# A change to a kernel

A Trainium2 kernel in Tile for eight cores. Each change is traced through the code before it is run; then its result is given, and at the end why.

## The inputs

From the reference program:

~~~python
kernel_name = 'mk_recurrent_d1_jaxref_r8_dbb3de'
_drawn_inputs = setup_float32
def setup_float32(seed: int=0):
    np.random.seed(seed)
    _w = jnp.asarray
    def _L0_attn_setup():
        import jax, jax.numpy as jnp
        import numpy as np
        D_MODEL, NUM_HEADS, D_HEAD, SEQ, BATCH = (128, 16, 64, 512, 1)
        key = jax.random.key(0)
        ks = jax.random.split(key, 5)
        scale = 1.0 / np.sqrt(D_MODEL)
        x = jax.random.normal(ks[0], (BATCH, SEQ, D_MODEL), dtype=jnp.float32)
        W_K = jax.random.normal(ks[1], (NUM_HEADS, D_HEAD, D_MODEL), dtype=jnp.float32) * scale
        W_Q = jax.random.normal(ks[2], (NUM_HEADS, D_HEAD, D_MODEL), dtype=jnp.float32) * scale
        W_V = jax.random.normal(ks[3], (NUM_HEADS, D_HEAD, D_MODEL), dtype=jnp.float32) * scale
        W_O = jax.random.normal(ks[4], (D_MODEL, NUM_HEADS * D_HEAD), dtype=jnp.float32) * scale
        return {'x': x, 'W_K': W_K, 'W_Q': W_Q, 'W_V': W_V, 'W_O': W_O}
    _L0_attn_in = _L0_attn_setup()
    def _L0_ffn_setup():
        import jax, jax.numpy as jnp
        import numpy as np
        HIDDEN = 128
        INTER = 512
        key = jax.random.key(0)
        k1, k2, k3, k4, k5 = jax.random.split(key, 5)
        hidden_states = jax.random.normal(k1, (4, 256, HIDDEN), dtype=jnp.float32)
        W1 = jax.random.normal(k2, (HIDDEN, INTER), dtype=jnp.float32) * (1.0 / np.sqrt(HIDDEN))
        b1 = jax.random.normal(k3, (INTER,), dtype=jnp.float32) * 0.02
        W2 = jax.random.normal(k4, (INTER, HIDDEN), dtype=jnp.float32) * (1.0 / np.sqrt(INTER))
        b2 = jax.random.normal(k5, (HIDDEN,), dtype=jnp.float32) * 0.02
        return {'hidden_states': hidden_states, 'W1': W1, 'b1': b1, 'W2': W2, 'b2': b2}
    _L0_ffn_in = _L0_ffn_setup()
    _d = {'L0_attn_x': _L0_attn_in['x'], 'L0_attn_W_K': _L0_attn_in['W_K'], 'L0_attn_W_Q': _L0_attn_in['W_Q'], 'L0_attn_W_V': _L0_attn_in['W_V'], 'L0_attn_W_O': _L0_attn_in['W_O'], 'L0_ffn_W1': _L0_ffn_in['W1'], 'L0_ffn_b1': _L0_ffn_in['b1'], 'L0_ffn_W2': _L0_ffn_in['W2'], 'L0_ffn_b2': _L0_ffn_in['b2']}
    _x0 = _d['L0_attn_x']
    _d['L0_attn_x'] = jax.random.normal(jax.random.fold_in(jax.random.key(0), 1), (4, 1024, 128), dtype=_x0.dtype)
    del _x0
    return _d
def setup_float32(seed=0):
    import zlib
    import numpy as np
    out = dict(_drawn_inputs(seed))
    spreads = {}
    factors = {'L0_ffn_b1': 8.0, 'L0_ffn_b2': 8.0}
    for name, (base, spread) in spreads.items():
        noise = np.random.default_rng([zlib.crc32(name.encode()), seed]).standard_normal(out[name].shape)
        drawn = base * np.exp(spread * noise) if base else spread * noise
        out[name] = jnp.asarray(drawn.astype(out[name].dtype))
    for name, factor in factors.items():
        out[name] = (out[name] * factor).astype(out[name].dtype)
    return out
def setup_inputs():
    return {k: jnp.asarray(v).astype(jnp.bfloat16) for k, v in setup_float32(0).items()}
~~~

## The kernel

This version passes the check below.

~~~python
import concourse.bass as bass
from concourse import mybir
from concourse.masks import make_identity
BF = mybir.dt.bfloat16
F32 = mybir.dt.float32
ACTF = mybir.ActivationFunctionType
ALU = mybir.AluOpType
ET = mybir.EngineType
def input_shard_spec():
    return {
        "L0_attn_x": (("core_a", "core_b"), None, None),
        "L0_attn_W_K": ("hbm", None, None),
        "L0_attn_W_Q": ("hbm", None, None),
        "L0_attn_W_V": ("hbm", None, None),
        "L0_attn_W_O": (None, "hbm"),
    }
def kernel(tc, ins, outs):
    nc = tc.nc
    x, out = ins["L0_attn_x"], outs[0]
    psum = bass.MemoryType.PSUM
    with (
        tc.tile_pool(name="const", bufs=1) as cp,
        tc.tile_pool(name="work", bufs=2) as wp,
        tc.tile_pool(name="pt", bufs=8) as ptp,
        tc.tile_pool(name="ps_s", bufs=3, space=psum) as ps_s,
        tc.tile_pool(name="ps_z", bufs=1, space=psum) as ps_z,
        tc.tile_pool(name="ps_m", bufs=1, space=psum) as ps_m,
        tc.manual_schedule(engines={ET.PE, ET.Activation, ET.DVE}),
    ):
        xs = cp.tile([128, 4, 2, 128], BF, name="xs")
        xv = x[0].rearrange("(j p t) d -> p j t d", p=128, t=2)
        nc.sync.dma_start(out=xs[:, 0], in_=xv[:, 0])
        wq = cp.tile([128, 4, 128], BF, name="wq")
        wk = cp.tile([128, 4, 128], BF, name="wk")
        wv = cp.tile([128, 4, 128], BF, name="wv")
        wo = cp.tile([128, 4, 128], BF, name="wo")
        def wview(w):
            return w[:, :, :].rearrange("n h d -> (n h) d").rearrange("(p c) d -> p c d", p=128)
        nc.gpsimd.dma_start(out=wk[:], in_=wview(ins["L0_attn_W_K"]))
        nc.sync.dma_start(out=wq[:], in_=wview(ins["L0_attn_W_Q"]))
        for j in range(1, 4):
            nc.sync.dma_start(out=xs[:, j], in_=xv[:, j])
        nc.sync.dma_start(out=wv[:], in_=wview(ins["L0_attn_W_V"]))
        w1 = cp.tile([128, 4, 128], BF, name="w1")
        nc.sync.dma_start(out=w1[:], in_=ins["L0_ffn_W1"][:, :].rearrange("h (c i) -> h c i", c=4))
        b1 = cp.tile([128, 4], BF, name="b1")
        b2 = cp.tile([128, 128], BF, name="b2")
        with nc.allow_non_contiguous_dma("small bias loads"):
            nc.sync.dma_start(out=b1[:], in_=ins["L0_ffn_b1"][:].rearrange("(c i) -> i c", c=4))
            nc.sync.dma_start(out=b2[:], in_=ins["L0_ffn_b2"][:].partition_broadcast(128))
        w2 = cp.tile([128, 4, 128], BF, name="w2")
        nc.sync.dma_start(out=w2[:], in_=ins["L0_ffn_W2"][:, :].rearrange("(c i) h -> i c h", c=4))
        nc.sync.dma_start(out=wo[:], in_=ins["L0_attn_W_O"][:, :].rearrange("d (c f) -> d c f", c=4))
        eps = cp.tile([128, 1], F32, name="eps")
        nc.vector.memset(eps[:], 1e-5)
        ident = cp.tile([128, 128], BF, name="ident")
        make_identity(nc, ident[:])
        va = cp.tile([128, 8, 8, 65], BF, name="va")
        nc.gpsimd.memset(va[:, :, :, 64:65], 1.0)
        mv = cp.tile([128, 4, 2, 2], F32, name="mv")
        std = cp.tile([128, 4, 2], F32, name="std")
        rstd = cp.tile([128, 4, 2], F32, name="rstd")
        xn = cp.tile([128, 4, 2, 128], BF, name="xn")
        xh = cp.tile([128, 4, 2, 128], F32, name="xh")
        def ln_stat(j):
            sts = []
            for t in range(2):
                st = wp.tile([128, 6], F32, name="st", bufs=8)
                nc.vector.bn_stats(out=st[:], in_=xs[:, j, t])
                sts.append(st)
            for t in range(2):
                nc.vector.bn_aggr(out=mv[:, j, t], in_=sts[t][:])
        def ln_std(a, b):
            nc.scalar.activation(std[:, a:b], mv[:, a:b, :, 1], ACTF.Sqrt, bias=eps[:])
        def ln_rstd(a, b):
            nc.vector.reciprocal(rstd[:, a:b], std[:, a:b])
        def ln_norm(j, eng):
            for t in range(2):
                eng.tensor_scalar(
                    out=xn[:, j, t], in0=xs[:, j, t], scalar1=mv[:, j, t, 0:1], scalar2=rstd[:, j, t : t + 1],
                    op0=ALU.subtract, op1=ALU.mult,
                )
        wqT = cp.tile([128, 512], BF, name="wqT")
        wkT = cp.tile([128, 512], BF, name="wkT")
        wvT = cp.tile([128, 512], BF, name="wvT")
        woT = cp.tile([128, 4, 128], BF, name="woT")
        def wtrans(src, dst, scale=1.0, engine="act", il=True):
            p = ps_s.tile([128, 4, 128], BF, name="wtp", tag="s")
            for c in range(4):
                nc.tensor.transpose(p[:, c], src[:, c], ident[:])
            d = dst.rearrange("d (p c) -> d c p", c=4) if il else dst.rearrange("d (c p) -> d c p", c=4)
            if engine == "act":
                nc.scalar.activation(d, p[:], ACTF.Copy, scale=scale)
            else:
                nc.vector.tensor_scalar(out=d, in0=p[:], scalar1=scale, scalar2=None, op0=ALU.mult)
        xnT = cp.tile([128, 1024], BF, name="xnT")
        kq = cp.tile([128, 4, 2, 1024], BF, name="kq")
        def evict(engine, dst, src):
            if engine == "act":
                nc.scalar.copy(dst, src)
            else:
                nc.vector.tensor_copy(dst, src)
        def xtrans(jj):
            p = ps_m.tile([128, 2, 128], BF, name="xtp", tag="m")
            for t in range(2):
                nc.tensor.transpose(p[:, t], xn[:, jj, t], ident[:])
            nc.vector.tensor_copy(
                xnT[:, jj * 256 : jj * 256 + 256].rearrange("d (p t) -> d t p", t=2), p[:]
            )
        def kqproj(cs, jj, engine="dve"):
            p = ps_s.tile([128, len(cs), 2, 256], F32, name="kqp", tag="s")
            cols = slice(jj * 256, jj * 256 + 256)
            for i, c in enumerate(cs):
                for k, w in enumerate((wkT, wqT)):
                    nc.tensor.matmul(p[:, i, k], w[:, c * 128 : c * 128 + 128], xnT[:, cols], start=True, stop=True)
            evict(engine, kq[:, cs[0] : cs[-1] + 1, :, cols], p[:])
        def vproj(jj, engine="dve"):
            p = ps_s.tile([128, 2, 8, 64], F32, name="vp", tag="s")
            for t in range(2):
                kt = 2 * jj + t
                nc.tensor.matmul(p[:, t].rearrange("p h e -> p (h e)"), xnT[:, kt * 128 : kt * 128 + 128], wvT[:], start=True, stop=True)
            evict(engine, va[:, 2 * jj : 2 * jj + 2, :, 0:64], p[:])
        hT = cp.tile([128, 4, 1024], BF, name="hT")
        g = cp.tile([128, 4, 2, 128], F32, name="g")
        def ffn_h(jj):
            p = ps_s.tile([128, 4, 256], F32, name="hp", tag="s")
            cols = slice(jj * 256, jj * 256 + 256)
            for k in range(4):
                nc.tensor.matmul(p[:, k], w1[:, k], xnT[:, cols], start=True, stop=True)
            for k in range(4):
                nc.vector.tensor_scalar(
                    out=hT[:, k, cols], in0=p[:, k], scalar1=b1[:, k : k + 1], scalar2=0.0,
                    op0=ALU.add, op1=ALU.max,
                )
        def ffn_y(jj):
            p = ps_m.tile([128, 2, 128], F32, name="yp", tag="m")
            for t in range(2):
                for k in range(4):
                    hv = hT[:, k, jj * 256 : jj * 256 + 256].rearrange("i (p t) -> i t p", t=2)
                    nc.tensor.matmul(p[:, t], hv[:, t], w2[:, k], start=(k == 0), stop=(k == 3))
            y = wp.tile([128, 2, 128], F32, name="y")
            nc.vector.tensor_tensor(out=y[:], in0=p[:], in1=b2[:].unsqueeze(1).to_broadcast([128, 2, 128]), op=ALU.add)
            th = wp.tile([128, 2, 128], F32, name="th")
            nc.scalar.activation(th[:], y[:], ACTF.Tanh, scale=0.5)
            yt = wp.tile([128, 2, 128], F32, name="yt")
            nc.gpsimd.tensor_tensor(out=yt[:], in0=th[:], in1=y[:], op=ALU.mult)
            nc.gpsimd.tensor_tensor(out=g[:, jj], in0=yt[:], in1=y[:], op=ALU.add)
            ydone.add(jj)
        ydone = set()
        units = []
        for jj in range(4):
            for c in range(4):
                units.append((jj, c, [2 * jj, 2 * jj + 1], True))
                for k in range(0, 2 * jj, 2):
                    units.append((jj, c, [k, k + 1], False))
        pts = {}
        def scores(u):
            jj, c, kts, diag = units[u]
            p = ps_s.tile([128, 2, 512], F32, name="sp", tag="s")
            for i, kt in enumerate(kts):
                q0 = 128 if (diag and i == 1) else 0
                n = 256 - q0
                for hh in range(2):
                    rows = slice(hh * 64, hh * 64 + 64)
                    nc.tensor.matmul(
                        p[:, hh, i * 256 : i * 256 + n],
                        kq[rows, c, 0, kt * 128 : kt * 128 + 128],
                        kq[rows, c, 1, jj * 256 + q0 : jj * 256 + 256],
                        start=(i == 0), stop=(i == 1), skip_group_check=True,
                    )
            pt = ptp.tile([128, 2, 512], BF, name="pt")
            w = 384 if diag else 512
            nc.scalar.activation(pt[:, :, 0:w], p[:, :, 0:w], ACTF.Exp, scale=0.125)
            if diag:
                v = pt[:].rearrange("p h (s q) -> p h s q", s=2)[:, :, :, 0:128]
                nc.gpsimd.affine_select(
                    out=v, in_=v, pattern=[[0, 2], [0, 2], [1, 128]], compare_op=ALU.is_ge, fill=0.0,
                    base=0, channel_multiplier=-1,
                )
            pts[u] = pt
        zps = {}
        zTs = {}
        rden = cp.tile([128, 64], F32, name="rden")
        def av(u):
            jj, c, kts, diag = units[u]
            first = diag
            last = u + 1 == len(units) or units[u + 1][3]
            if first:
                zps[jj, c] = ps_z.tile([128, 2, 2, 65], F32, name="zp", tag="z")
            z = zps[jj, c]
            pt = pts.pop(u)
            st = first
            for i, kt in enumerate(kts):
                for hh in range(2):
                    for t in range(2):
                        if diag and i == 1:
                            if t == 0:
                                continue
                            lhs = pt[:, hh, 256:384]
                        else:
                            lhs = pt[:, hh, i * 256 + t * 128 : i * 256 + t * 128 + 128]
                        nc.tensor.matmul(
                            z[:, t, hh], lhs, va[:, kt, 2 * c + hh], start=st, stop=last and i == 1,
                            skip_group_check=True,
                        )
                        st = False
            if last:
                zfin(jj, c)
        def zfin(jj, c):
            z = zps.pop((jj, c))
            r = rden[:, (jj * 4 + c) * 4 : (jj * 4 + c) * 4 + 4]
            nc.vector.reciprocal(r.rearrange("p (t h) -> p t h", t=2), z[:, :, :, 64])
            zs = wp.tile([128, 2, 2, 64], BF, name="zs", bufs=5)
            nc.vector.tensor_tensor(
                out=zs[:], in0=z[:, :, :, 0:64],
                in1=r.rearrange("p (t h) -> p t h", t=2).unsqueeze(3).to_broadcast([128, 2, 2, 64]), op=ALU.mult,
            )
            zTs[jj, c] = zs
        zTt = {}
        def ztrans(jj, c):
            zs = zTs.pop((jj, c))
            p = ps_m.tile([128, 256], BF, name="ztp", tag="m")
            for t in range(2):
                nc.tensor.transpose(p[:, t * 128 : t * 128 + 128], zs[:, t].rearrange("p h e -> p (h e)"), ident[:])
            zt = wp.tile([128, 256], BF, name="zt", bufs=8)
            nc.vector.tensor_copy(zt[:], p[:])
            zTt[jj, c] = zt
        def outproj(jj):
            last = jj == 3
            p = ps_m.tile([128, 2, 128], F32, name="op", tag="m")
            for t in range(2):
                for c in range(4):
                    zv = zTt[jj, c][:].rearrange("f (p t) -> f t p", t=2)
                    nc.tensor.matmul(p[:, t], zv[:, t], woT[:, c], start=(c == 0), stop=(c == 3))
            sg = wp.tile([128, 2, 128], F32, name="sg")
            nc.vector.tensor_tensor(out=sg[:], in0=p[:], in1=g[:, jj], op=ALU.mult)
            mine = wp.tile([128, 256], BF, name="mine", bufs=4)
            (nc.vector if last else nc.gpsimd).tensor_tensor(
                out=mine[:].rearrange("p (t d) -> p t d", t=2), in0=sg[:], in1=xh[:, jj], op=ALU.add
            )
            every = wp.tile([128, 8, 256], BF, name="every", bufs=4)
            with tc.collective(replica_groups=[list(range(8))], shared_outs=[every[:]], sems=1) as cc:
                (recv,) = cc.sems
                inc = cc.remote_dma_broadcast_einops(every[:], mine[:], remote_sem=recv, repeat="R p f -> S p R f")
                cc.wait_inc(recv, inc, acquire=[every[:]])
            ob = wp.tile([128, 4, 256], BF, name="ob", bufs=4)
            ev = every[:].rearrange("p (b h) f -> p b h f", h=2)
            ov = out[:, jj * 256 : jj * 256 + 256, :].rearrange("b (p t) d -> p b (t d)", t=2)
            hs = (slice(0, 2), slice(2, 4)) if last else (slice(0, 4),)
            for h in hs:
                (nc.vector if last else nc.gpsimd).tensor_tensor(out=ob[:, h], in0=ev[:, h, 0], in1=ev[:, h, 1], op=ALU.add)
                nc.sync.dma_start(out=ov[:, h], in_=ob[:, h])
        ln_stat(0)
        ln_std(0, 1)
        ln_stat(1)
        ln_rstd(0, 1)
        ln_norm(0, nc.vector)
        wtrans(wk, wkT[:])
        wtrans(wq, wqT[:])
        ln_stat(2)
        ln_stat(3)
        ln_std(1, 4)
        xtrans(0)
        ln_rstd(1, 4)
        kqproj([0, 1], 0)
        for j in range(1, 4):
            ln_norm(j, nc.gpsimd)
        nc.gpsimd.tensor_scalar(out=xh[:], in0=xs[:], scalar1=0.5, scalar2=0.0, op0=ALU.mult, op1=ALU.add)
        n = len(units)
        nvis = n // 2
        vis_block = [units[2 * v][0] for v in range(nvis)]
        fill = {
            0: [lambda: kqproj([2, 3], 0), lambda: xtrans(1), lambda: kqproj([0, 1], 1), lambda: kqproj([2, 3], 1)],
            1: [
                lambda: vproj(1), lambda: xtrans(2), lambda: ffn_h(0), lambda: kqproj([0, 1], 2),
                lambda: kqproj([2, 3], 2), lambda: ffn_y(0), lambda: vproj(2),
            ],
            2: [
                lambda: ffn_h(1), lambda: xtrans(3), lambda: ffn_h(2), lambda: ffn_y(1), lambda: kqproj([0, 1], 3),
                lambda: kqproj([2, 3], 3), lambda: vproj(3), lambda: ffn_y(2), lambda: ffn_h(3),
            ],
            3: [lambda: ffn_y(3)],
        }
        def take(v):
            if v >= nvis:
                return []
            jj = vis_block[v]
            left = sum(1 for w in range(v, nvis) if vis_block[w] == jj)
            k = -(-len(fill[jj]) // left)
            todo, fill[jj] = fill[jj][:k], fill[jj][k:]
            return todo
        pend_z, want = [], []
        for v in range(nvis + 1):
            if v < nvis:
                scores(2 * v)
                scores(2 * v + 1)
            if v == 0:
                wtrans(wv, wvT[:])
                vproj(0, "act")
            zdone = []
            tr = take(v)
            for i in (2 * v - 2, 2 * v - 1):
                if i >= 0:
                    av(i)
                    if i + 1 == n or units[i + 1][3]:
                        zdone.append(units[i][:2])
                if tr:
                    tr.pop(0)()
            for f in tr:
                f()
            for jc in pend_z:
                if jc == (0, 0):
                    wtrans(wo, woT[:].rearrange("p c f -> p (c f)"), scale=0.5, engine="dve", il=False)
                ztrans(*jc)
                if jc[1] == 3:
                    want.append(jc[0])
            pend_z = zdone
            while want and want[0] in ydone:
                outproj(want.pop(0))
        for jc in pend_z:
            ztrans(*jc)
            if jc[1] == 3:
                outproj(jc[0])
~~~

## The check

Each version is built for the chip and then run in the instruction-level simulator with its race detector on. The run must end, and the outputs must be finite and agree with the reference within bounds. A version can fail by a data race, a semaphore race, a deadlock, NaN or inf, wrong values, a read of memory that it has not written, or a refusal by the build. The simulator fills memory that was never written with NaN and refuses most reads of bytes that still belong to an earlier tile. Tile gives a tile its slot at its first write; tiles of one tag take their slots in the order in which the code first writes them, while other ready work may be reordered; a deadlock over slots is found when the kernel is built. The race detector takes semaphore waits and drains, with what follows from them, as order. Queue order serves between TensorE's matmuls and transposes, except in the row-tile case below; on another engine it does not order a compute instruction's write after an earlier compute instruction's read, whatever the distance. It also counts as data races, when nothing orders them, two engines on one PSUM bank and 32-partition quadrant, reads included; two matmuls from different row tiles of one tiling mode into one bank and quadrant; and two Pool instructions in which different Q7 cores both read or both write the same 16 partitions, the cores being counted from each operand's start partition. A wait on an engine's compute instruction covers its earlier compute instructions. Most reads of SBUF or PSUM bytes last written under another tensor's name are refused, padding included.

## Change 1, to the kernel above

~~~diff
--- before.py
+++ after.py
@@ -21,7 +21,7 @@
     with (
         tc.tile_pool(name="const", bufs=1) as cp,
         tc.tile_pool(name="work", bufs=2) as wp,
-        tc.tile_pool(name="pt", bufs=8) as ptp,
+        tc.tile_pool(name="pt", bufs=14) as ptp,
         tc.tile_pool(name="ps_s", bufs=3, space=psum) as ps_s,
         tc.tile_pool(name="ps_z", bufs=1, space=psum) as ps_z,
         tc.tile_pool(name="ps_m", bufs=1, space=psum) as ps_m,
@@ -29,36 +29,44 @@
     ):
         xs = cp.tile([128, 4, 2, 128], BF, name="xs")
         xv = x[0].rearrange("(j p t) d -> p j t d", p=128, t=2)
-        nc.sync.dma_start(out=xs[:, 0], in_=xv[:, 0])
         wq = cp.tile([128, 4, 128], BF, name="wq")
         wk = cp.tile([128, 4, 128], BF, name="wk")
         wv = cp.tile([128, 4, 128], BF, name="wv")
         wo = cp.tile([128, 4, 128], BF, name="wo")
-        def wview(w):
-            return w[:, :, :].rearrange("n h d -> (n h) d").rearrange("(p c) d -> p c d", p=128)
-        nc.gpsimd.dma_start(out=wk[:], in_=wview(ins["L0_attn_W_K"]))
-        nc.sync.dma_start(out=wq[:], in_=wview(ins["L0_attn_W_Q"]))
-        for j in range(1, 4):
-            nc.sync.dma_start(out=xs[:, j], in_=xv[:, j])
-        nc.sync.dma_start(out=wv[:], in_=wview(ins["L0_attn_W_V"]))
         w1 = cp.tile([128, 4, 128], BF, name="w1")
-        nc.sync.dma_start(out=w1[:], in_=ins["L0_ffn_W1"][:, :].rearrange("h (c i) -> h c i", c=4))
+        w2 = cp.tile([128, 4, 128], BF, name="w2")
         b1 = cp.tile([128, 4], BF, name="b1")
         b2 = cp.tile([128, 128], BF, name="b2")
+        def wview(name):
+            return ins[name][:, :, :].rearrange("n h d -> (n h) d").rearrange("(c p) d -> p c d", p=128)
+        wkv, wqv, wvv = wview("L0_attn_W_K"), wview("L0_attn_W_Q"), wview("L0_attn_W_V")
+        nc.sync.dma_start(out=xs[:, 0], in_=xv[:, 0])
+        nc.sync.dma_start(out=wk[:, 0], in_=wkv[:, 0])
+        nc.sync.dma_start(out=wq[:, 0], in_=wqv[:, 0])
+        nc.sync.dma_start(out=xs[:, 1], in_=xv[:, 1])
+        nc.sync.dma_start(out=wv[:, 0], in_=wvv[:, 0])
+        nc.sync.dma_start(out=xs[:, 2], in_=xv[:, 2])
+        nc.sync.dma_start(out=xs[:, 3], in_=xv[:, 3])
+        for w, v in ((wk, wkv), (wq, wqv), (wv, wvv)):
+            nc.sync.dma_start(out=w[:, 1:4], in_=v[:, 1:4])
+        nc.sync.dma_start(out=w1[:], in_=ins["L0_ffn_W1"][:, :].rearrange("h (c i) -> h c i", c=4))
         with nc.allow_non_contiguous_dma("small bias loads"):
             nc.sync.dma_start(out=b1[:], in_=ins["L0_ffn_b1"][:].rearrange("(c i) -> i c", c=4))
             nc.sync.dma_start(out=b2[:], in_=ins["L0_ffn_b2"][:].partition_broadcast(128))
-        w2 = cp.tile([128, 4, 128], BF, name="w2")
         nc.sync.dma_start(out=w2[:], in_=ins["L0_ffn_W2"][:, :].rearrange("(c i) h -> i c h", c=4))
         nc.sync.dma_start(out=wo[:], in_=ins["L0_attn_W_O"][:, :].rearrange("d (c f) -> d c f", c=4))
-        eps = cp.tile([128, 1], F32, name="eps")
-        nc.vector.memset(eps[:], 1e-5)
+        nc.scalar.preload_act_table_set("exp_and_others")
+        wz = cp.tile([128, 512], BF, name="wz")
+        nc.vector.memset(wz[:], 0.0)
         ident = cp.tile([128, 128], BF, name="ident")
         make_identity(nc, ident[:])
         va = cp.tile([128, 8, 8, 65], BF, name="va")
         nc.gpsimd.memset(va[:, :, :, 64:65], 1.0)
         mv = cp.tile([128, 4, 2, 2], F32, name="mv")
-        std = cp.tile([128, 4, 2], F32, name="std")
+        vpe = cp.tile([128, 4, 2], F32, name="vpe")
+        cst = cp.tile([128, 2, 4, 2], F32, name="cst")
+        nc.gpsimd.memset(cst[:, 0], 1e-5)
+        nc.gpsimd.memset(cst[:, 1], -0.5)
         rstd = cp.tile([128, 4, 2], F32, name="rstd")
         xn = cp.tile([128, 4, 2, 128], BF, name="xn")
         xh = cp.tile([128, 4, 2, 128], F32, name="xh")
@@ -70,36 +78,40 @@
                 sts.append(st)
             for t in range(2):
                 nc.vector.bn_aggr(out=mv[:, j, t], in_=sts[t][:])
-        def ln_std(a, b):
-            nc.scalar.activation(std[:, a:b], mv[:, a:b, :, 1], ACTF.Sqrt, bias=eps[:])
         def ln_rstd(a, b):
-            nc.vector.reciprocal(rstd[:, a:b], std[:, a:b])
+            nc.gpsimd.tensor_tensor(out=vpe[:, a:b], in0=mv[:, a:b, :, 1], in1=cst[:, 0, a:b], op=ALU.add)
+            nc.gpsimd.tensor_tensor(out=rstd[:, a:b], in0=vpe[:, a:b], in1=cst[:, 1, a:b], op=ALU.pow)
         def ln_norm(j, eng):
             for t in range(2):
                 eng.tensor_scalar(
                     out=xn[:, j, t], in0=xs[:, j, t], scalar1=mv[:, j, t, 0:1], scalar2=rstd[:, j, t : t + 1],
                     op0=ALU.subtract, op1=ALU.mult,
                 )
-        wqT = cp.tile([128, 512], BF, name="wqT")
-        wkT = cp.tile([128, 512], BF, name="wkT")
-        wvT = cp.tile([128, 512], BF, name="wvT")
+        wkT = cp.tile([128, 4, 128], BF, name="wkT")
+        wqT = cp.tile([128, 4, 128], BF, name="wqT")
+        wvT = cp.tile([128, 4, 128], BF, name="wvT")
         woT = cp.tile([128, 4, 128], BF, name="woT")
-        def wtrans(src, dst, scale=1.0, engine="act", il=True):
-            p = ps_s.tile([128, 4, 128], BF, name="wtp", tag="s")
-            for c in range(4):
-                nc.tensor.transpose(p[:, c], src[:, c], ident[:])
-            d = dst.rearrange("d (p c) -> d c p", c=4) if il else dst.rearrange("d (c p) -> d c p", c=4)
-            if engine == "act":
-                nc.scalar.activation(d, p[:], ACTF.Copy, scale=scale)
-            else:
-                nc.vector.tensor_scalar(out=d, in0=p[:], scalar1=scale, scalar2=None, op0=ALU.mult)
-        xnT = cp.tile([128, 1024], BF, name="xnT")
-        kq = cp.tile([128, 4, 2, 1024], BF, name="kq")
         def evict(engine, dst, src):
             if engine == "act":
                 nc.scalar.copy(dst, src)
             else:
                 nc.vector.tensor_copy(dst, src)
+        def wtrans(jobs):
+            n = sum(b - a for _, _, a, b, _, _ in jobs)
+            p = ps_s.tile([128, n, 128], BF, name="wtp", tag="s")
+            o = 0
+            for src, dst, a, b, scale, engine in jobs:
+                for c in range(a, b):
+                    nc.tensor.transpose(p[:, o + c - a], src[:, c], ident[:])
+                if engine == "act":
+                    nc.scalar.activation(dst[:, a:b], p[:, o : o + b - a], ACTF.Copy, scale=scale)
+                else:
+                    nc.vector.tensor_scalar(
+                        out=dst[:, a:b], in0=p[:, o : o + b - a], scalar1=scale, scalar2=None, op0=ALU.mult
+                    )
+                o += b - a
+        xnT = cp.tile([128, 1024], BF, name="xnT")
+        kq = cp.tile([128, 4, 2, 1024], BF, name="kq")
         def xtrans(jj):
             p = ps_m.tile([128, 2, 128], BF, name="xtp", tag="m")
             for t in range(2):
@@ -107,26 +119,46 @@
             nc.vector.tensor_copy(
                 xnT[:, jj * 256 : jj * 256 + 256].rearrange("d (p t) -> d t p", t=2), p[:]
             )
-        def kqproj(cs, jj, engine="dve"):
-            p = ps_s.tile([128, len(cs), 2, 256], F32, name="kqp", tag="s")
+        def kq0(jj, e1, e2):
+            p = ps_s.tile([128, 2, 256], F32, name="kq0p", tag="s")
             cols = slice(jj * 256, jj * 256 + 256)
-            for i, c in enumerate(cs):
-                for k, w in enumerate((wkT, wqT)):
-                    nc.tensor.matmul(p[:, i, k], w[:, c * 128 : c * 128 + 128], xnT[:, cols], start=True, stop=True)
-            evict(engine, kq[:, cs[0] : cs[-1] + 1, :, cols], p[:])
-        def vproj(jj, engine="dve"):
-            p = ps_s.tile([128, 2, 8, 64], F32, name="vp", tag="s")
+            for k, w in enumerate((wkT, wqT)):
+                nc.tensor.matmul(p[:, k], w[:, 0], xnT[:, cols], start=(k == 0), stop=(k == 1), skip_group_check=True)
+            if e1 == e2:
+                evict(e1, kq[:, 0, :, cols], p[:])
+            else:
+                evict(e1, kq[:, 0, 0, cols], p[:, 0])
+                evict(e2, kq[:, 0, 1, cols], p[:, 1])
+        def v0(jj, engine):
+            p = ps_m.tile([128, 2, 128], F32, name="v0p", tag="m")
             for t in range(2):
                 kt = 2 * jj + t
-                nc.tensor.matmul(p[:, t].rearrange("p h e -> p (h e)"), xnT[:, kt * 128 : kt * 128 + 128], wvT[:], start=True, stop=True)
-            evict(engine, va[:, 2 * jj : 2 * jj + 2, :, 0:64], p[:])
+                nc.tensor.matmul(
+                    p[:, t], xnT[:, kt * 128 : kt * 128 + 128], wvT[:, 0],
+                    start=(t == 0), stop=(t == 1), skip_group_check=True,
+                )
+            evict(engine, va[:, 2 * jj : 2 * jj + 2, 0:2, 0:64], p[:].rearrange("p t (h e) -> p t h e", h=2))
+        def kqproj(c, half, engine="dve"):
+            p = ps_s.tile([128, 2, 512], F32, name="kqp", tag="s")
+            cols = slice(half * 512, half * 512 + 512)
+            for k, w in enumerate((wkT, wqT)):
+                nc.tensor.matmul(p[:, k], w[:, c], xnT[:, cols], start=True, stop=True)
+            evict(engine, kq[:, c, :, cols], p[:])
+        def vproj(c, engine="dve"):
+            p = ps_s.tile([128, 8, 128], F32, name="vp", tag="s")
+            for kt in range(8):
+                nc.tensor.matmul(
+                    p[:, kt], xnT[:, kt * 128 : kt * 128 + 128], wvT[:, c],
+                    start=(kt % 4 == 0), stop=(kt % 4 == 3), skip_group_check=True,
+                )
+            evict(engine, va[:, :, 2 * c : 2 * c + 2, 0:64], p[:].rearrange("p k (h e) -> p k h e", h=2))
         hT = cp.tile([128, 4, 1024], BF, name="hT")
         g = cp.tile([128, 4, 2, 128], F32, name="g")
         def ffn_h(jj):
             p = ps_s.tile([128, 4, 256], F32, name="hp", tag="s")
             cols = slice(jj * 256, jj * 256 + 256)
             for k in range(4):
-                nc.tensor.matmul(p[:, k], w1[:, k], xnT[:, cols], start=True, stop=True)
+                nc.tensor.matmul(p[:, k], w1[:, k], xnT[:, cols], start=(k % 2 == 0), stop=(k % 2 == 1), skip_group_check=True)
             for k in range(4):
                 nc.vector.tensor_scalar(
                     out=hT[:, k, cols], in0=p[:, k], scalar1=b1[:, k : k + 1], scalar2=0.0,
@@ -145,25 +177,36 @@
             yt = wp.tile([128, 2, 128], F32, name="yt")
             nc.gpsimd.tensor_tensor(out=yt[:], in0=th[:], in1=y[:], op=ALU.mult)
             nc.gpsimd.tensor_tensor(out=g[:, jj], in0=yt[:], in1=y[:], op=ALU.add)
-            ydone.add(jj)
-        ydone = set()
         units = []
-        for jj in range(4):
-            for c in range(4):
+        for c in range(3):
+            for jj in range(4):
                 units.append((jj, c, [2 * jj, 2 * jj + 1], True))
                 for k in range(0, 2 * jj, 2):
                     units.append((jj, c, [k, k + 1], False))
+        for jj in range(4):
+            units.append((jj, 3, [2 * jj, 2 * jj + 1], True))
+        for jj in range(4):
+            for k in range(0, 2 * jj, 2):
+                units.append((jj, 3, [k, k + 1], False))
+        n = len(units)
+        avseq = []
+        for c in range(4):
+            for jj in range(4):
+                grp = [u for u in range(n) if units[u][0] == jj and units[u][1] == c]
+                grp = grp[1:] + grp[:1] if c < 3 else grp
+                for i, u in enumerate(grp):
+                    avseq.append((u, i == 0, i == len(grp) - 1))
         pts = {}
         def scores(u):
             jj, c, kts, diag = units[u]
             p = ps_s.tile([128, 2, 512], F32, name="sp", tag="s")
             for i, kt in enumerate(kts):
                 q0 = 128 if (diag and i == 1) else 0
-                n = 256 - q0
+                w = 256 - q0
                 for hh in range(2):
                     rows = slice(hh * 64, hh * 64 + 64)
                     nc.tensor.matmul(
-                        p[:, hh, i * 256 : i * 256 + n],
+                        p[:, hh, i * 256 : i * 256 + w],
                         kq[rows, c, 0, kt * 128 : kt * 128 + 128],
                         kq[rows, c, 1, jj * 256 + q0 : jj * 256 + 256],
                         start=(i == 0), stop=(i == 1), skip_group_check=True,
@@ -178,16 +221,15 @@
                     base=0, channel_multiplier=-1,
                 )
             pts[u] = pt
-        zps = {}
-        zTs = {}
-        rden = cp.tile([128, 64], F32, name="rden")
-        def av(u):
+        cur = {}
+        rden = cp.tile([128, 4, 4, 2, 2], F32, name="rden")
+        zsb = {}
+        ztb = {}
+        def av(u, first, last):
             jj, c, kts, diag = units[u]
-            first = diag
-            last = u + 1 == len(units) or units[u + 1][3]
             if first:
-                zps[jj, c] = ps_z.tile([128, 2, 2, 65], F32, name="zp", tag="z")
-            z = zps[jj, c]
+                cur["z"] = ps_z.tile([128, 2, 2, 65], F32, name="zp", tag="z")
+            z = cur["z"]
             pt = pts.pop(u)
             st = first
             for i, kt in enumerate(kts):
@@ -205,32 +247,27 @@
                         )
                         st = False
             if last:
-                zfin(jj, c)
-        def zfin(jj, c):
-            z = zps.pop((jj, c))
-            r = rden[:, (jj * 4 + c) * 4 : (jj * 4 + c) * 4 + 4]
-            nc.vector.reciprocal(r.rearrange("p (t h) -> p t h", t=2), z[:, :, :, 64])
-            zs = wp.tile([128, 2, 2, 64], BF, name="zs", bufs=5)
-            nc.vector.tensor_tensor(
-                out=zs[:], in0=z[:, :, :, 0:64],
-                in1=r.rearrange("p (t h) -> p t h", t=2).unsqueeze(3).to_broadcast([128, 2, 2, 64]), op=ALU.mult,
-            )
-            zTs[jj, c] = zs
-        zTt = {}
-        def ztrans(jj, c):
-            zs = zTs.pop((jj, c))
-            p = ps_m.tile([128, 256], BF, name="ztp", tag="m")
-            for t in range(2):
-                nc.tensor.transpose(p[:, t * 128 : t * 128 + 128], zs[:, t].rearrange("p h e -> p (h e)"), ident[:])
-            zt = wp.tile([128, 256], BF, name="zt", bufs=8)
-            nc.vector.tensor_copy(zt[:], p[:])
-            zTt[jj, c] = zt
+                if jj == 0:
+                    zsb[c] = wp.tile([128, 4, 2, 2, 64], BF, name="zs")
+                r = rden[:, c, jj]
+                nc.vector.reciprocal(r, z[:, :, :, 64])
+                nc.vector.tensor_tensor(
+                    out=zsb[c][:, jj], in0=z[:, :, :, 0:64], in1=r.unsqueeze(3).to_broadcast([128, 2, 2, 64]), op=ALU.mult
+                )
+        def ztrans(c, a, b):
+            if a == 0:
+                ztb[c] = cp.tile([128, 4, 256], BF, name=f"zt{c}")
+            p = ps_m.tile([128, b - a, 2, 128], BF, name="ztp", tag="m")
+            for jj in range(a, b):
+                for t in range(2):
+                    nc.tensor.transpose(p[:, jj - a, t], zsb[c][:, jj, t].rearrange("p h e -> p (h e)"), ident[:])
+            nc.vector.tensor_copy(ztb[c][:, a:b], p[:].rearrange("p j t q -> p j (t q)"))
         def outproj(jj):
             last = jj == 3
             p = ps_m.tile([128, 2, 128], F32, name="op", tag="m")
             for t in range(2):
                 for c in range(4):
-                    zv = zTt[jj, c][:].rearrange("f (p t) -> f t p", t=2)
+                    zv = ztb[c][:, jj].rearrange("f (p t) -> f t p", t=2)
                     nc.tensor.matmul(p[:, t], zv[:, t], woT[:, c], start=(c == 0), stop=(c == 3))
             sg = wp.tile([128, 2, 128], F32, name="sg")
             nc.vector.tensor_tensor(out=sg[:], in0=p[:], in1=g[:, jj], op=ALU.mult)
@@ -250,74 +287,77 @@
             for h in hs:
                 (nc.vector if last else nc.gpsimd).tensor_tensor(out=ob[:, h], in0=ev[:, h, 0], in1=ev[:, h, 1], op=ALU.add)
                 nc.sync.dma_start(out=ov[:, h], in_=ob[:, h])
+        warm = ps_s.tile([128, 512], F32, name="warm", tag="s")
+        for _ in range(8):
+            nc.tensor.matmul(warm[:], wz[:, 0:128], wz[:], start=True, stop=True)
         ln_stat(0)
-        ln_std(0, 1)
-        ln_stat(1)
         ln_rstd(0, 1)
         ln_norm(0, nc.vector)
-        wtrans(wk, wkT[:])
-        wtrans(wq, wqT[:])
+        wtrans([(wk, wkT, 0, 1, 1.0, "act"), (wq, wqT, 0, 1, 1.0, "act")])
+        xtrans(0)
+        ln_stat(1)
+        ln_rstd(1, 2)
+        kq0(0, "dve", "act")
+        ln_norm(1, nc.gpsimd)
         ln_stat(2)
         ln_stat(3)
-        ln_std(1, 4)
-        xtrans(0)
-        ln_rstd(1, 4)
-        kqproj([0, 1], 0)
-        for j in range(1, 4):
-            ln_norm(j, nc.gpsimd)
+        ln_rstd(2, 4)
+        ln_norm(2, nc.gpsimd)
+        ln_norm(3, nc.gpsimd)
         nc.gpsimd.tensor_scalar(out=xh[:], in0=xs[:], scalar1=0.5, scalar2=0.0, op0=ALU.mult, op1=ALU.add)
-        n = len(units)
+        pre = {
+            0: [lambda: xtrans(1), lambda: wtrans([(wv, wvT, 0, 1, 1.0, "dve")]), lambda: kq0(1, "act", "dve")],
+        }
+        fill = {
+            0: [
+                lambda: v0(0, "act"), lambda: xtrans(2), lambda: v0(1, "dve"), lambda: kq0(2, "act", "dve"),
+                lambda: xtrans(3), lambda: v0(2, "dve"), lambda: kq0(3, "act", "dve"), lambda: v0(3, "dve"),
+                lambda: wtrans([(wk, wkT, 1, 4, 1.0, "dve"), (wq, wqT, 1, 4, 1.0, "dve")]),
+                lambda: kqproj(1, 0),
+                lambda: wtrans([(wv, wvT, 1, 4, 1.0, "dve"), (wo, woT, 0, 4, 0.5, "dve")]),
+                lambda: kqproj(1, 1),
+            ],
+            1: [lambda: vproj(1), lambda: ffn_h(0), lambda: kqproj(2, 0), lambda: ffn_h(1), lambda: kqproj(2, 1), lambda: ffn_y(0), lambda: vproj(2), lambda: ffn_y(1)],
+            2: [lambda: ffn_h(2), lambda: kqproj(3, 0), lambda: ffn_h(3), lambda: kqproj(3, 1), lambda: ffn_y(2), lambda: vproj(3), lambda: ffn_y(3)],
+            3: [],
+        }
+        sched = {
+            0: 3, 1: 3, 2: 2, 3: 2, 4: 2,
+        }
         nvis = n // 2
-        vis_block = [units[2 * v][0] for v in range(nvis)]
-        fill = {
-            0: [lambda: kqproj([2, 3], 0), lambda: xtrans(1), lambda: kqproj([0, 1], 1), lambda: kqproj([2, 3], 1)],
-            1: [
-                lambda: vproj(1), lambda: xtrans(2), lambda: ffn_h(0), lambda: kqproj([0, 1], 2),
-                lambda: kqproj([2, 3], 2), lambda: ffn_y(0), lambda: vproj(2),
-            ],
-            2: [
-                lambda: ffn_h(1), lambda: xtrans(3), lambda: ffn_h(2), lambda: ffn_y(1), lambda: kqproj([0, 1], 3),
-                lambda: kqproj([2, 3], 3), lambda: vproj(3), lambda: ffn_y(2), lambda: ffn_h(3),
-            ],
-            3: [lambda: ffn_y(3)],
-        }
-        def take(v):
-            if v >= nvis:
-                return []
-            jj = vis_block[v]
-            left = sum(1 for w in range(v, nvis) if vis_block[w] == jj)
-            k = -(-len(fill[jj]) // left)
-            todo, fill[jj] = fill[jj][:k], fill[jj][k:]
-            return todo
-        pend_z, want = [], []
+        ai = 0
+        zq = []
         for v in range(nvis + 1):
+            c = min(v // 5, 3)
             if v < nvis:
                 scores(2 * v)
+                if v == 0:
+                    for f in pre[0]:
+                        f()
                 scores(2 * v + 1)
-            if v == 0:
-                wtrans(wv, wvT[:])
-                vproj(0, "act")
-            zdone = []
-            tr = take(v)
-            for i in (2 * v - 2, 2 * v - 1):
-                if i >= 0:
-                    av(i)
-                    if i + 1 == n or units[i + 1][3]:
-                        zdone.append(units[i][:2])
-                if tr:
-                    tr.pop(0)()
-            for f in tr:
+            left = 5 - v % 5
+            k = sched.get(v, -(-len(fill[c]) // left))
+            todo, fill[c] = fill[c][:k], fill[c][k:]
+            q, zq = zq, []
+            if todo:
+                todo.pop(0)()
+            while ai < n and avseq[ai][0] < 2 * v:
+                u, first, last = avseq[ai]
+                av(u, first, last)
+                ai += 1
+                if todo:
+                    todo.pop(0)()
+                if last:
+                    zq.append(units[u][:2])
+            for f in todo:
                 f()
-            for jc in pend_z:
-                if jc == (0, 0):
-                    wtrans(wo, woT[:].rearrange("p c f -> p (c f)"), scale=0.5, engine="dve", il=False)
-                ztrans(*jc)
-                if jc[1] == 3:
-                    want.append(jc[0])
-            pend_z = zdone
-            while want and want[0] in ydone:
-                outproj(want.pop(0))
-        for jc in pend_z:
-            ztrans(*jc)
-            if jc[1] == 3:
-                outproj(jc[0])
+            for jj, c in q:
+                if c < 3:
+                    if jj == 3:
+                        ztrans(c, 0, 4)
+                else:
+                    ztrans(c, jj, jj + 1)
+                    outproj(jj)
+        for jj, c in zq:
+            ztrans(c, jj, jj + 1)
+            outproj(jj)
~~~

### Trace

1. The diff, hunk by hunk.
 - Pool `pt` goes from 8 to 14 slots.
 - Weight loads are split into slice 0 and slices 1:4, all on `nc.sync`. The view becomes `(c p) d -> p c d`.
 - `eps` and `std` go. `wz`, `vpe`, `cst` and an activation table preload arrive.
 - `ln_rstd` becomes an add and a `pow` on GpSimd.
 - `wtrans` takes a job list into one PSUM tile, tag "s".
 - `kqproj`/`vproj` are recut per c. `kq0` (tag "s") and `v0` (tag "m") are new. `ffn_h` changes its start flags.
 - `units` becomes c-major, with `avseq` giving a separate order for the value matmuls.
 - `av`, `ztrans` and `outproj` use `cur`, `zsb`, `ztb` and a five-dimensional `rden`.
 - The driver gains warm matmuls, `pre`, a new `fill`, and `sched`.

2. Weight layout. `(c p) d` puts row c*128+p at `w[p, c]`. Transposing slice c gives `dst[:, c]` = [d, p], which is the column block c that the old interleaved copy produced. Chunk c holds heads 2c and 2c+1, matching `rows = hh*64`. Closed. `wo` keeps `d (c f) -> d c f`, and its copy keeps scale 0.5. Closed.

3. PSUM sizes. `ps_s` has three slots of at most [128,2,512] fp32 = 4096 bytes, so six banks. `vp` is 8*128*4 = 4096, and the largest `wtp` is 7*128*2 = 1792. `ps_m`: `ztp` with four blocks is 4*2*128*2 = 2048, one bank. `ps_z`: 2*2*65*4 = 1040, one bank. The total is eight banks, so it fits.

4. Accumulation flags. Does a later matmul without start add onto old data?
 - `kq0`: k=0 starts in one 2048-byte bank, and k=1 writes columns 256..511.
 - The Trainium skill's PSUM page says that a starting matmul clears the bits of the whole bank on its quadrants, and that a matmul without the flag overwrites where the bit is clear. So k=1 overwrites.
 - `v0`: 1024 bytes, the same form. `vproj`: kt 0..3 fill bank 0 and kt 4..7 fill bank 1, with a start at 0 and 4. `ffn_h`: 1024 bytes per k, with a start at 0 and 2.
 - All use disjoint columns. Closed.

5. Two engines on a bank. `kq0(0, "dve", "act")` reads `p[:, 0]` on DVE and `p[:, 1]` on ACT from one bank, and `wtrans` transposes wq into a bank that ACT reads for wk. Each pair lies within one tile, and Tile serializes same-bank pairs of different engines within a tensor. Closed.

6. Layer norm operands. `vpe` and `rstd` are SBUF tiles. `cst[:, 0]` and `cst[:, 1]` are set by memsets before use, and `mv[:, a:b, :, 1]` is written by `ln_stat(j)` before each `ln_rstd`. The calls cover 0:1, 1:2 and 2:4. GpSimd touches no PSUM here, and all operands start at partition 0, so each core reads its own partitions. Whether the Pool engine accepts `pow` the Trainium skill does not say. No printed line refuses it.

7. Unit numbers. For c=0: u0=(0,[0,1] diag), u1=(1,[2,3] diag), u2=(1,[0,1]), u3=(2,[4,5] diag), u4, u5, u6=(3,[6,7] diag), u7..u9. That is ten per c, with c=3 taking the four diagonals 30..33 and then 34..39. In all n=40 and nvis=20, five visits per c.

8. `pt` slots. Can 14 be exceeded?
 - Visit 1 leaves 1, 2, 3. Visit 2 consumes 2, 1. Visit 3 consumes 4, 5, 3. Visit 4 consumes 7. Visit 5 consumes 8, 9, 6.
 - At c=3, visit 16 consumes 30, 31. Visit 17 consumes nothing and leaves 32..35. Visit 18 writes 36, 37, so six are live, and consumes 34, 32, 35. Visit 20 consumes 38, 39.
 - The peak of six is under 14. Closed.

9. Groups in `z`. `avseq` keeps each (c, jj) contiguous, so a single `cur["z"]` suffices. For c<3 the first unit of a multi-unit group is off-diagonal and writes all four blocks. A diagonal first unit also writes both t with i=0. Closed.

10. Who writes `kq` before each `scores`?
 - Setup calls `kq0(0)`, which gives columns 0..255 of c=0. At visit 0, `scores(0)` uses those.
 - `pre[0]` then runs xtrans(1), wtrans(wv) and kq0(1), giving columns 256..511. `scores(1)`, jj=1, uses those.
 - `sched` at 0 is 3, so `todo` is `v0(0)`, `xtrans(2)`, `v0(1)`. The fourth entry, `lambda: kq0(2, "act", "dve")`, stays in `fill[0]`.

11. Visit 1. `scores(2 * v)` is u2 (jj=1, kts 0 and 1): columns 0..255 of K and 256..511 of Q, both written. `scores(2 * v + 1)` is u3 = (2, 0, [4, 5], True). It reads `kq[rows, 0, 0, 512:640]` and `kq[rows, 0, 1, 512:768]`, then K 640:768.
 - Is there an earlier writer? `kq0(2)` is the only writer of c=0, columns 512..767, since `kqproj` is called with c of 1, 2 and 3 only.
 - It sits in visit 1's `todo` (kq0(2), xtrans(3), v0(2)), taken by `todo, fill[c] = fill[c][:k], fill[c][k:]` after both `scores` calls. `pre` runs only under `if v == 0`.
 - So the read precedes the write in program order. Tile derives its dependencies from that order, so it would make `kq0(2)` wait for the read, not the reverse. TensorE is also manually scheduled.
 - `kq` is a tile of a one-buffer pool that nothing has filled there, so the operand bytes were never written and hold the NaN fill.

12. Remaining places. `kq0(3)` goes out at visit 2, before u6 at visit 3. `kqproj(1, 1)` goes out at visit 4, before u10. `fill[1]` is cut 2, 2, 2, 1, 1, so `kqproj(2, 1)` is at visit 7 and `vproj(2)` at visit 8. `fill[2]` is cut 2, 2, 1, 1, 1, so `vproj(3)` is at visit 13. `v0(0)` at visit 0 precedes av(0) at visit 1. All in time.

13. Tail. `zsb` has two slots: `zsb[2]`, written at visit 11, follows `ztrans(0, 0, 4)` at visit 6. `ztb[2]` is filled at visit 16, before `outproj(0)` at visit 17. Closed.

14. Weighing. The one certain fault is step 11: at visit 1 the diagonal scores of query block 2 read 256 columns each of K and Q of chunk 0 that no instruction has written yet, on every schedule. The forecast is a read of never-written memory. If that read were let through, its NaN fill would reach the Exp and the outputs, so a NaN report is the alternative form. The `pow` legality is open but ranks lower.

Verdict before the run: it reads memory that it has not written, or goes out of bounds (chance of passing: 4 in 100).

### Result

The version read memory that it had not written, or went out of bounds.

~~~text
concourse.bass_interp.WorkerFailure: Worker process crashed during simulation: 1 (exit code 1), 2 (exit code 1), 3 (exit code 1), 4 (exit code 1), 5 (exit code 1), 6 (exit code 1), 7 (exit code 1), 8 (exit code 1)
Worker 1 raised RuntimeError: Attempt to read data for sbuf tensor kq_161 (id: 29) accessed memory that's uninitialized
(The other workers' errors are in this exception's `raised`, and on stderr.)
~~~

## Trying a fix

Step 11 found this fault: the message's `kq_161` is the tile `kq`, refused as uninitialized. `kq0(2)` has to go out before visit 1's scores; exchanging it with `v0(1)` puts it third in visit 0's `todo`, behind its `xtrans(2)`, and leaves `sched` unchanged.

~~~diff
--- before.py
+++ after.py
@@ -311,5 +311,5 @@
         fill = {
             0: [
-                lambda: v0(0, "act"), lambda: xtrans(2), lambda: v0(1, "dve"), lambda: kq0(2, "act", "dve"),
+                lambda: v0(0, "act"), lambda: xtrans(2), lambda: kq0(2, "act", "dve"), lambda: v0(1, "dve"),
                 lambda: xtrans(3), lambda: v0(2, "dve"), lambda: kq0(3, "act", "dve"), lambda: v0(3, "dve"),
                 lambda: wtrans([(wk, wkT, 1, 4, 1.0, "dve"), (wq, wqT, 1, 4, 1.0, "dve")]),
~~~

Columns 512 to 767 of chunk 0 are now written in visit 0, before unit 3 reads them. `v0(1)` moves to visit 1, still ahead of `av(1)` in visit 2, and `kq0(3)` stays in visit 2, before unit 6. No slot count or space total changes. What remains is a fault hidden behind the crash, such as wrong values from the Pool `pow` or a race in the PSUM tags. Chance of passing: 88 in 100.

The patched version passed the check.

The run confirms that `kq0(2)` in third place lets the program end with the right outputs, with the added Pool `pow` lines kept; it was not run on a chip. The patch cures the fault: the writer now goes out before the read. It gives up only `v0(1)`'s place in visit 0, one visit earlier than now, and no part of the change. The code shows no other place to mend.

## Why change 1 failed

A read needs an earlier writer in program order; the rule comes from the code and the message. Before the change, block 2's `kqproj` calls stood in `fill[1]`, which `take` emptied by block 1's last visit, before any block 2 scores. A chip would be harmed too: u3's scores would use whatever SBUF held there, giving wrong values.

The trace in hindsight. The forecast of the trace was right. Steps 10 and 11 decided it, and they hold. The message confirms the tensor.

Step 12's cut of `fill[1]` holds as well: eight entries, with `sched` ending at visit 4, give 2, 2, 2, 1, 1.

Step 6 left `pow` on the Pool engine open. The failing version already reached simulation and the patched version keeps those lines, so the check accepts it; the chip is not run.

To carry over. When work is handed out by a per-visit quota, list for each visit which producers have been issued before its first consumer, as the count taken decides the order as much as the list does.
